# A change to a kernel

A Trainium2 kernel in Tile for eight cores. Each change is traced through the code before it is run; then its result is given, and at the end why.

## The inputs

From the reference program:

~~~python
kernel_name = 'mk_seq_preln_d1_jaxref_r4_86093f'
~~~

The reference program's inputs, by name, type and shape, before any split over the cores:

~~~text
L0_attn_hidden_states: bfloat16 [2, 2048, 256]
L0_attn_Wq: bfloat16 [256, 256]
L0_attn_bq: bfloat16 [256]
L0_attn_Wk: bfloat16 [256, 256]
L0_attn_bk: bfloat16 [256]
L0_attn_Wv: bfloat16 [256, 256]
L0_attn_bv: bfloat16 [256]
L0_attn_Ws: bfloat16 [256, 256]
L0_attn_bs: bfloat16 [256]
L0_ffn_Wg: bfloat16 [256, 8]
L0_ffn_bg: bfloat16 [8]
L0_ffn_W1: bfloat16 [8, 256, 1024]
L0_ffn_b1: bfloat16 [8, 1024]
L0_ffn_W2: bfloat16 [8, 1024, 256]
L0_ffn_b2: bfloat16 [8, 256]
~~~

## The kernel

This version passes the check below.

~~~python
import numpy as np
import concourse.bass as bass
from concourse import mybir
from concourse.masks import make_identity
from concourse.kernels.custom_comms.mesh import tile_mesh_allgather_device
BF = mybir.dt.bfloat16
F32 = mybir.dt.float32
I32 = mybir.dt.int32
AF = mybir.ActivationFunctionType
ALU = mybir.AluOpType
AX = mybir.AxisListType
ET = mybir.EngineType
EPS = 1e-5
LIMIT = 60.0
NE = 8
CAP = 64
def input_shard_spec():
    return {"L0_attn_hidden_states": (None, ("core_a", "core_b", "hbm"), None)}
def kernel(tc, ins, outs):
    nc = tc.nc
    x = ins["L0_attn_hidden_states"]
    out = outs[0]
    V, S, T, G, SY = nc.vector, nc.scalar, nc.tensor, nc.gpsimd, nc.sync
    from contextlib import ExitStack
    es = ExitStack()
    const = es.enter_context(tc.sbuf_pool(name="const", bufs=1))
    work = es.enter_context(tc.sbuf_pool(name="work", bufs=2))
    ppool = es.enter_context(tc.sbuf_pool(name="probs", bufs=4))
    psC = es.enter_context(tc.psum_pool(name="psC", bufs=1))
    psM = es.enter_context(tc.psum_pool(name="psM", bufs=1))
    psS = es.enter_context(tc.psum_pool(name="psS", bufs=3))
    wide, turn = [True], [0]
    def misc(shape, dt=F32):
        turn[0] ^= 1
        if wide[0] and turn[0]:
            return psS.tile(shape, dt, tag="sc", name="scm")
        return psM.tile(shape, dt, tag="m", name="m")
    def score_tile(shape=(128, 2, 512), dt=F32):
        return psS.tile(list(shape), dt, tag="sc", name="sc")
    es.enter_context(tc.manual_schedule(engines={ET.PE, ET.Activation, ET.SP}))
    def after(inst, other, cls=mybir.DependencyClass.NoSync):
        tc.add_manual_dep(
            inst.ins, other.ins.name,
            mybir.DependencyInfo(cls, mybir.DependencyReason.DATA),
            reason="keeps the first exchange ahead")
    wraw = {}
    raws = work.tile([128, 4, 2, 256], BF, tag="h", name="raws", bufs=2)
    xt = [const.tile([128, 2, 256], BF, name=f"xt{b}") for b in range(2)]
    def load_x(b):
        SY.dma_start(out=xt[b][:], in_=x[b].rearrange("(p j) d -> p j d", j=2))
    def load_w(n, eng):
        t = raws[:, len(wraw)]
        eng.dma_start(out=t, in_=ins["L0_attn_" + n].rearrange("(a p) e -> p a e", p=128))
        wraw[n] = t
    load_x(0)
    load_w("Wk", S)
    ident = const.tile([128, 128], BF, name="ident")
    identf = const.tile([128, 128], F32, name="identf")
    make_identity(nc, ident[:])
    KA = const.tile([128, 4, 8, 256], BF, name="KA")
    VA = const.tile([128, 4, 8, 2, 8, 18], BF, name="VA")
    Kg = [KA[:, i] for i in range(4)]
    Vg = [VA[:, i].rearrange("p r j h d -> p r (j h d)") for i in range(4)]
    NK = const.tile([128, 8, 2], F32, name="NK")
    cm = tc.collective(replica_groups=[list(range(8))], shared_outs=Kg + Vg + [NK[:]], sems=9)
    cc = cm.__enter__()
    vraw = const.tile([8, 128], BF, name="vraw")
    V.memset(vraw[:], 0.0)
    for i, n in enumerate(("L0_attn_bq", "L0_attn_bs")):
        G.dma_start(out=vraw[2 * i : 2 * i + 2, :], in_=ins[n].rearrange("(a p) -> a p", p=128))
    load_w("Wv", SY)
    bv_bc = const.tile([128, 256], BF, name="bv_bc")
    SY.dma_start(out=bv_bc[:], in_=ins["L0_attn_bv"][:].partition_broadcast(128))
    load_w("Wq", S)
    load_w("Ws", SY)
    load_x(1)
    hm = np.zeros((128, 20), np.float32)
    for p in range(128):
        hm[p, (p // 16) % 4] = 1.0
    hm[:, 4:12] = np.arange(8)
    for p in range(128):
        hm[p, 12 + p // 16] = 1.0
    hmask = const.tile([128, 20], F32, name="hmask")
    SY.dma_start(out=hmask[:], in_=nc.inline_tensor(hm, name="hm")[:])
    vl = [const.tile([128, 2, 2, 8, 18], BF, name=f"vl{b}") for b in range(2)]
    kl = [const.tile([128, 2, 256], BF, name=f"kl{b}") for b in range(2)]
    for b in range(2):
        V.memset(vl[b][:, :, :, :, 16:18], 1.0)
    hb = const.tile([128, 8], BF, name="hb")
    V.tensor_copy(hb[:], hmask[:, 12:20])
    w1 = const.tile([128, NE, 2, 1024], BF, name="w1")
    w2 = const.tile([128, NE, 8, 256], BF, name="w2")
    vecs = const.tile([128, 128], BF, name="vecs")
    bg_bc = const.tile([128, NE], BF, name="bg_bc")
    wg_bf = const.tile([128, 2, NE], BF, name="wg_bf")
    b2 = const.tile([NE, 256], BF, name="b2")
    pc = np.zeros((128, CAP + 128), np.float32)
    pc[:, :CAP] = np.arange(CAP) + 1
    pc[:, CAP:] = (np.arange(128)[:, None] < np.arange(128)[None, :])
    pcon = const.tile([128, CAP + 128], F32, name="pcon")
    tri = const.tile([128, 128], BF, name="tri")
    one = const.tile([128, 1], BF, name="one")
    V.memset(one[:], 1.0)
    iota = pcon[:, 0:CAP]
    wg = const.tile([128, 2, NE], F32, name="wg")
    def late_loads():
        SY.dma_start(out=vecs[0:64, :], in_=ins["L0_ffn_b1"].rearrange("e (c p) -> (e c) p", p=128))
        SY.dma_start(out=bg_bc[:], in_=ins["L0_ffn_bg"][:].partition_broadcast(128))
        SY.dma_start(out=wg_bf[:], in_=ins["L0_ffn_Wg"].rearrange("(a p) e -> p a e", p=128))
        SY.dma_start(out=b2[:], in_=ins["L0_ffn_b2"][:, :])
        after(G.tensor_copy(wg[:], wg_bf[:]), built[0])
        SY.dma_start(out=pcon[:], in_=nc.inline_tensor(pc, name="pc")[:])
        after(G.tensor_copy(tri[:], pcon[:, CAP:]), built[0])
    def weight_loads(behind):
        for e in range(NE):
            i = SY.dma_start(out=w1[:, e], in_=ins["L0_ffn_W1"][e].rearrange("(a p) f -> p a f", p=128))
            if e == 0:
                after(i, behind, mybir.DependencyClass.Sync)
        for e in range(NE):
            SY.dma_start(out=w2[:, e], in_=ins["L0_ffn_W2"][e].rearrange("(c p) d -> p c d", p=128))
    warm = const.tile([128, 1], F32, name="warm")
    epst = const.tile([128, 1], F32, name="epst")
    V.memset(warm[:], 1.0)
    V.memset(epst[:], EPS)
    S.activation(warm[:], warm[:], AF.Sqrt)
    mhalf = const.tile([128, 1], F32, name="mhalf")
    V.memset(mhalf[:], -0.5)
    def rstd_of(var, tag):
        ve = work.tile([128, 1], F32, tag=tag + "ve", name="ve")
        G.tensor_tensor(ve[:], var, epst[:], ALU.add)
        y = work.tile([128, 1], F32, tag=tag + "y", name="y")
        G.tensor_tensor(y[:], ve[:], mhalf[:], ALU.pow)
        return y
    xnT = [const.tile([128, 2, 256], BF, name=f"xnT{b}") for b in range(2)]
    def ln(b):
        st = work.tile([128, 2, 6], F32, tag="st", name="st")
        mv = work.tile([128, 2, 2], F32, tag="mv", name="mv")
        for j in range(2):
            V.bn_stats(st[:, j, :], xt[b][:, j, :])
        for j in range(2):
            V.bn_aggr(mv[:, j, :], st[:, j, :])
        sd = work.tile([128, 2], F32, tag="sd", name="sd")
        rs = work.tile([128, 2], F32, tag="rs", name="rs")
        if b == 0:
            S.activation(sd[:], mv[:, :, 1], AF.Sqrt, bias=epst[:])
            V.reciprocal(rs[:], sd[:])
        else:
            G.tensor_tensor(sd[:], mv[:, :, 1], epst[:].to_broadcast([128, 2]), ALU.add)
            G.tensor_tensor(rs[:], sd[:], mhalf[:].to_broadcast([128, 2]), ALU.pow)
        return mv, rs
    def ln_apply(b, mv, rs):
        xn = work.tile([128, 2, 256], BF, tag="xn", name="xn")
        for j in range(2):
            V.tensor_scalar(xn[:, j, :], xt[b][:, j, :], mv[:, j, 0:1], rs[:, j : j + 1], ALU.subtract, ALU.mult)
        return xn
    def prep_tr(b, xn):
        ps = misc([128, 2, 256], BF)
        for j in range(2):
            for eb in range(2):
                T.transpose(ps[:, eb, j * 128 : (j + 1) * 128], xn[:, j, eb * 128 : (eb + 1) * 128], ident[:])
        (S.copy if b else V.tensor_copy)(xnT[b][:], ps[:])
    def prep_k(b, rts=(0, 1)):
        for rt in rts:
            ps = misc([128, 256])
            for eb in range(2):
                T.matmul(ps[:], wT["Wk"][:, eb, rt * 128 : (rt + 1) * 128], xnT[b][:, eb, :], start=eb == 0, stop=eb == 1)
            V.tensor_copy(kl[b][:, rt, :], ps[:])
    vps = {}
    def prep_v(b):
        ps = misc([128, 2, 256])
        for j in range(2):
            for eb in range(2):
                T.matmul(ps[:, j, :], xnT[b][:, eb, j * 128 : (j + 1) * 128], wT["Wv"][:, eb, :], start=eb == 0, stop=eb == 1)
        vps[b] = ps
    def prep_v_add(b, rt):
        ps = vps[b]
        V.tensor_tensor(vl[b][:, rt, :, :, 0:16], ps[:, :, rt * 128 : (rt + 1) * 128].rearrange("p j (h d) -> p j h d", d=16),
                        bv_bc[:, rt * 128 : (rt + 1) * 128].rearrange("p (h d) -> p h d", d=16).unsqueeze(1).to_broadcast([128, 2, 8, 16]), ALU.add)
    def exchange(i, dst, src):
        inc = cc.remote_dma_broadcast_einops(dst, src, remote_sem=cc.sems[i], repeat="R p f -> S p R f")
        cc.wait_inc(cc.sems[i], inc, acquire=[dst])
    def send_k(b, r):
        exchange(4 * b + r, Kg[2 * b + r], kl[b][:, r, :])
    def send_v(b, r):
        exchange(4 * b + 2 + r, Vg[2 * b + r], vl[b][:, r].rearrange("p j h d -> p (j h d)"))
    qx = {}
    thq = work.tile([128, 4, 2, 128], BF, tag="h", name="thq", bufs=2)
    def proj(n, c):
        ps = misc([128, 2, 128])
        for rt in range(2):
            for eb in range(2):
                T.matmul(ps[:, rt, :], wT[n][:, eb, rt * 128 : (rt + 1) * 128], xnT[c // 2][:, eb, (c % 2) * 128 : (c % 2 + 1) * 128], start=eb == 0, stop=eb == 1)
        return ps
    def prep_s(c):
        ps = proj("Ws", c)
        for rt in range(2):
            S.activation(thq[:, c, rt, :], ps[:, rt, :], AF.Tanh, bias=hbs[:, rt : rt + 1], scale=0.5)
    def prep_q(c):
        ps = proj("Wq", c)
        q1 = work.tile([128, 2, 128], BF, tag="q1", name="q1", bufs=1)
        s1 = work.tile([128, 2, 128], BF, tag="s1", name="s1", bufs=1)
        cs_ = slice(c * 128, (c + 1) * 128)
        for rt in range(2):
            V.tensor_scalar(q1[:, rt, :], ps[:, rt, :], bq[:, rt : rt + 1], None, ALU.add)
        V.tensor_scalar(s1[:], thq[:, c], 0.05, 1.0, ALU.mult, ALU.add)
        V.tensor_tensor(qs[:, :, cs_], q1[:], s1[:], ALU.mult)
    def build_qx(c):
        t = work.tile([128, 2, 4, 128], BF, tag="qx", name="qx", bufs=2)
        for j in range(4):
            last = V.tensor_scalar(t[:, :, j, :], qs[:, :, c * 128 : (c + 1) * 128], hmask[:, j : j + 1], None, ALU.mult)
        qx[c] = t
        return last
    built = []
    qs = const.tile([128, 2, 512], BF, name="qs")
    slow = const.tile([128, 64, 16], BF, name="slow")
    use = const.tile([128, 1], mybir.dt.uint16, name="use")
    V.memset(use[:], 0)
    V.memset(slow[:], 0.0)
    nk = const.tile([128, 2], F32, name="nk")
    got = []
    def guard_norms():
        sq = work.tile([128, 2, 2, 512], BF, tag="h", name="sq", bufs=2)
        ksq, qsq = [sq[:, 0, :, 256 * b : 256 * b + 256] for b in range(2)], sq[:, 1]
        for b in range(2):
            V.tensor_tensor(ksq[b], kl[b][:], kl[b][:], ALU.mult)
        V.tensor_tensor(qsq, qs[:], qs[:], ALU.mult)
        ps = misc([128, 2, 8, 8])
        for rt in range(2):
            for j in range(4):
                T.matmul(ps[:, 0, 4 * rt + j, :], ksq[j // 2][:, rt, (j % 2) * 128 : (j % 2 + 1) * 128], hb[:], start=True, stop=True)
                T.matmul(ps[:, 1, 4 * rt + j, :], qsq[:, rt, j * 128 : (j + 1) * 128], hb[:], start=True, stop=True)
        V.tensor_reduce(nk[:], ps[:].rearrange("p k a h -> p k (a h)"), AX.X, ALU.max)
        inc = cc.remote_dma_broadcast_einops(NK[:], nk[:], remote_sem=cc.sems[8], repeat="R p f -> S p R f")
        cc.wait_inc(cc.sems[8], inc, acquire=[NK[:]])
        cm.__exit__(None, None, None)
    flag = const.tile([1, 1], I32, name="flag")
    def guard_flag():
        g2 = work.tile([128, 2], F32, tag="g2", name="g2")
        got.append(V.tensor_reduce(g2[:], NK[:].rearrange("p r k -> p k r"), AX.X, ALU.max))
        ps = misc([1, 2, 128])
        for k in range(2):
            T.transpose(ps[:, k, :], g2[:, k : k + 1], identf[:])
        m = work.tile([1, 2], F32, tag="gm", name="gm")
        V.tensor_reduce(m[:], ps[:], AX.X, ALU.max)
        V.tensor_scalar(flag[:], m[:, 0:1], m[:, 1:2], (4.0 * LIMIT) ** 2, ALU.mult, ALU.is_le)
    def load_weights():
        load_wgb()
        weight_loads(got[0])
    def slow_rows(qf, scr, g, h, cj):
        p, pT = scr[:, 0].rearrange("p a f -> p (a f)"), scr[:, 1]
        at_ = bass.ds(g * 16 + cj * 8 + h, 1)
        q = qf[:, at_, :].rearrange("p a s -> p (a s)")
        mx = work.tile([128, 4], F32, tag="mx", name="mx", bufs=1)
        def scores(i):
            ps = misc([128, 512])
            T.matmul(ps[:], q, KA[:, bass.ds(g, 1), 2 * i : 2 * i + 2, :].rearrange("p a r f -> p (a r f)"), start=True, stop=True)
            return ps
        for i in range(4):
            V.tensor_reduce(mx[:, i : i + 1], scores(i)[:], AX.X, ALU.max)
        m1 = work.tile([128, 1], F32, tag="m1", name="m1", bufs=1)
        V.tensor_reduce(m1[:], mx[:], AX.X, ALU.max)
        nm = work.tile([128, 1], F32, tag="nm", name="nm", bufs=1)
        V.tensor_scalar(nm[:], m1[:], -0.25, None, ALU.mult)
        for i in range(4):
            S.activation(p[:, i * 512 : (i + 1) * 512], scores(i)[:], AF.Exp, bias=nm[:], scale=0.25)
        for a in range(2):
            pt = misc([128, 8, 128], BF)
            for i in range(8):
                T.transpose(pt[:, i, :], p[:, (8 * a + i) * 128 : (8 * a + i + 1) * 128], ident[:])
            V.tensor_copy(pT[:, 8 * a : 8 * a + 8, :], pt[:])
        ac = misc([128, 17])
        for i in range(16):
            v = VA[:, bass.ds(g, 1), i // 2, i % 2, bass.ds(h, 1), 0:17]
            T.matmul(ac[:], pT[:, i, :], v.rearrange("p a b d -> p (a b d)"), start=i == 0, stop=i == 15)
        rc = work.tile([128, 1], F32, tag="src", name="src", bufs=1)
        V.reciprocal(rc[:], ac[:, 16:17])
        V.tensor_scalar(slow[:, at_, :].rearrange("p a d -> p (a d)"), ac[:, 0:16], rc[:], None, ALU.mult)
    def guard():
        fast = nc.values_load(flag[0:1, 0:1], min_val=0, max_val=1)
        with tc.If(fast == 0):
            V.memset(use[:], 1)
            qf = work.tile([128, 64, 128], BF, tag="h", name="qf", bufs=2)
            scr = work.tile([128, 2, 16, 128], BF, tag="h", name="scr", bufs=2)
            qv = qf[:].rearrange("p (b r c h) s -> p r h b c s", b=2, r=2, c=2)
            for h in range(8):
                for rt in range(2):
                    V.tensor_scalar(qv[:, rt, h], qs[:, rt, :].rearrange("p (b c s) -> p b c s", b=2, c=2), hmask[:, 12 + h : 13 + h], None, ALU.mult)
            with tc.For_i(0, 4) as g:
                with tc.For_i(0, 8) as h:
                    with tc.For_i(0, 2) as cj:
                        slow_rows(qf, scr, g, h, cj)
    slots = [(c, g, j, rt) for c in range(4) for rt in range(2) for g in range(8) for j in range(2)]
    sc_tiles, p_tiles, accs = {}, {}, {}
    def emit_scores(k):
        c, g, j, rt = slots[k]
        ps = score_tile()
        for rg in range(2):
            sl = slice(64 * rg, 64 * rg + 64)
            T.matmul(ps[:, rg, :], KA[sl, 2 * (c // 2) + rt, g, j * 128 : (j + 1) * 128], qx[c][sl, rt, :, :], start=True, stop=True)
        sc_tiles[k] = ps
    def emit_exp(k):
        p = ppool.tile([128, 2, 512], BF, tag="p", name="p")
        S.activation(p[:], sc_tiles.pop(k)[:], AF.Exp, scale=0.25)
        p_tiles[k] = p
    def emit_ctx(k):
        c, g, j, rt = slots[k]
        if k % 32 == 0:
            accs[c] = psC.tile([128, 16, 17], F32, tag="acc", name="acc")
        p = p_tiles.pop(k)
        for rg in range(2):
            for jj in range(4):
                h = rt * 8 + rg * 4 + jj
                T.matmul(
                    accs[c][:, h, :],
                    p[:, rg, jj * 128 : (jj + 1) * 128],
                    VA[:, 2 * (c // 2) + rt, g, j, h - 8 * rt, 0:17],
                    start=(k % 32 == 0 and rg == 0 and jj == 0),
                    stop=(k % 32 == 31 and rg == 1 and jj == 3),
                    skip_group_check=True,
                )
    x2, x2n, x2b, xf, hpre, lg = {}, {}, {}, {}, {}, {}
    xm = const.tile([128, 4, 2, 128], BF, name="xm")
    wt = const.tile([128, 4, NE], F32, name="wt")
    acc = const.tile([128, 4, 256], F32, name="acc")
    sums = {}
    def post_copy(c):
        sums[c] = work.tile([128, 16, 17], F32, tag="xg", name="cs", bufs=1)
        V.tensor_copy(sums[c][:], accs.pop(c)[:])
    def post_norm(c):
        cs = accs.pop(3) if c == 3 else sums.pop(c)
        rc = work.tile([128, 16], F32, tag="rc", name="rc")
        V.reciprocal(rc[:], cs[:, :, 16])
        t = work.tile([128, 16, 16], F32, tag="x2", name="x2")
        V.tensor_tensor(t[:], cs[:, :, 0:16], rc[:].unsqueeze(2).to_broadcast([128, 16, 16]), ALU.mult)
        tf = t[:].rearrange("p h d -> p (h d)")
        sv = slow[:].rearrange("p (b r c h) d -> p b c r (h d)", b=2, r=2, c=2)
        V.copy_predicated(tf.rearrange("p (r x) -> p r x", r=2), use[:].unsqueeze(2).to_broadcast([128, 2, 128]), sv[:, c // 2, c % 2])
        V.tensor_tensor(tf, tf, xt[c // 2][:, c % 2, :], ALU.add)
        x2[c] = tf
        st = work.tile([128, 6], F32, tag="st2", name="st2")
        V.bn_stats(st[:], tf)
        mv = work.tile([128, 1, 2], F32, tag="mv2", name="mv2")
        V.bn_aggr(mv[:, 0, :], st[:])
        rs = rstd_of(mv[:, 0, 1:2], "m")
        n = work.tile([128, 256], F32, tag="x2n", name="x2n", bufs=1)
        V.tensor_scalar(n[:], tf, mv[:, 0, 0:1], rs[:, 0:1], ALU.subtract, ALU.mult)
        x2n[c] = n
        nb = work.tile([128, 256], BF, tag="x2b", name="x2b", bufs=4)
        G.tensor_copy(nb[:], n[:])
        x2b[c] = nb
    def post_tr(c):
        ps = misc([128, 2, 128])
        for eb in range(2):
            T.transpose(ps[:, eb, :], x2n[c][:, eb * 128 : (eb + 1) * 128], identf[:])
        f = work.tile([128, 2, 128], F32, tag="xf", name="xf", bufs=1)
        V.tensor_copy(f[:], ps[:])
        xf[c] = f
    wgb = const.tile([128, NE, 256], BF, name="wgb")
    wgd = nc.dram_tensor("wg_by_expert", [NE, 256], BF)
    def load_wgb():
        ps = misc([NE, 256], BF)
        for eb in range(2):
            T.transpose(ps[:, eb * 128 : (eb + 1) * 128], wg_bf[:, eb, :], ident[:])
        t = work.tile([NE, 256], BF, tag="h", name="wgt", bufs=2)
        V.tensor_copy(t[:], ps[:])
        i = SY.dma_start(out=wgd[:, :], in_=t[:])
        j = SY.dma_start(out=wgb[:], in_=wgd[:, :].partition_broadcast(128))
        after(j, i, mybir.DependencyClass.Sync)
    def gate_mm(c):
        l = work.tile([128, NE], F32, tag="l", name="l")
        if c == 3:
            ps = misc([128, NE])
            for eb in range(2):
                T.matmul(ps[:], xf[c][:, eb, :], wg[:, eb, :], start=eb == 0, stop=eb == 1)
            V.tensor_tensor(l[:], ps[:], bg_bc[:], ALU.add)
        else:
            for e in range(NE):
                d = work.tile([128, 256], F32, tag="gd", name="gd", bufs=1)
                V.scalar_tensor_tensor(d[:], x2n[c][:], 1.0, wgb[:, e, :], ALU.mult, ALU.mult, accum_out=l[:, e : e + 1])
            V.tensor_tensor(l[:], l[:], bg_bc[:], ALU.add)
        m8 = work.tile([128, 8], F32, tag="m8", name="m8")
        V.max(m8[:], l[:])
        nmd = work.tile([128, 1], F32, tag="nmd", name="nmd")
        V.tensor_scalar(nmd[:], m8[:, 0:1], m8[:, 1:2], -0.5, ALU.add, ALU.mult)
        ix = work.tile([128, 8], mybir.dt.uint32, tag="ix", name="ix")
        V.max_index(ix[:], m8[:], l[:])
        fx = work.tile([128, 2], F32, tag="fx", name="fx")
        V.tensor_copy(fx[:], ix[:, 0:2])
        mk = work.tile([128, NE], F32, tag="mk", name="mk")
        V.tensor_scalar(mk[:], hmask[:, 4:12], fx[:, 0:1], None, ALU.is_equal)
        mb = work.tile([128, NE], BF, tag="mb", name="mb")
        V.scalar_tensor_tensor(mb[:], hmask[:, 4:12], fx[:, 1:2], mk[:], ALU.is_equal, ALU.max)
        lg[c] = (l, nmd, mb)
    def gate_act(c):
        l, nmd, mb = lg[c]
        mk = work.tile([128, NE], F32, tag="mkh", name="mkh")
        G.tensor_scalar(mk[:], mb[:], 0.5, None, ALU.mult)
        ex = work.tile([128, NE], F32, tag="ex", name="ex")
        S.activation(ex[:], l[:], AF.Tanh, bias=nmd[:])
        V.scalar_tensor_tensor(wt[:, c], ex[:], 1.0, mk[:], ALU.add, ALU.mult)
    wbs = {}
    def post_b2(c):
        ps = misc([NE, 128])
        T.transpose(ps[:], wt[:, c], identf[:])
        wb = work.tile([NE, 128], BF, tag="wb", name="wb")
        V.tensor_copy(wb[:], ps[:])
        wbs[c] = wb
    def post_b2b(c):
        ps2 = misc([128, 256])
        T.matmul(ps2[:], wbs[c][:], b2[:], start=True, stop=True)
        V.tensor_tensor(acc[:, c], ps2[:], x2[c], ALU.add)
    obs = {}
    ob01 = const.tile([128, 2, 256], BF, name="ob01")
    pk, xg, hs, ST, ys = {}, {}, {}, {}, {}
    cnt = const.tile([1, 3 * NE], F32, name="cnt")
    cmax = const.tile([1, 2], F32, name="cmax")
    fits = const.tile([1, 1], I32, name="fits")
    def pack_rank(c):
        l, nmd, mb = lg[c]
        pp = misc([128, 2, NE])
        ps, ps2 = pp[:, 0], pp[0:1, 1]
        T.matmul(ps, tri[:], mb[:], start=True, stop=True)
        T.matmul(ps2, one[:], mb[:], start=True, stop=True)
        pos = work.tile([128, NE], F32, tag="pos", name="pos")
        V.scalar_tensor_tensor(pos[:], ps, 1.0, mb[:], ALU.add, ALU.mult)
        P = work.tile([128, NE, CAP], BF, tag="P", name="P", bufs=1)
        V.tensor_tensor(P[:], iota.unsqueeze(1).to_broadcast([128, NE, CAP]), pos[:].unsqueeze(2).to_broadcast([128, NE, CAP]), ALU.is_equal)
        if c < 3:
            V.tensor_copy(cnt[:, c * NE : c * NE + NE], ps2)
        else:
            V.tensor_reduce(cmax[:, 1:2], ps2, AX.X, ALU.max)
            V.tensor_scalar(fits[:], cmax[:, 1:2], cmax[:, 0:1], CAP + 0.5, ALU.max, ALU.is_le)
        if c == 2:
            V.tensor_reduce(cmax[:, 0:1], cnt[:], AX.X, ALU.max)
        pk[c] = P
    def pack_gather(c, ebs=(0, 1)):
        if 0 in ebs:
            xg[c] = work.tile([128, 2, NE * CAP], BF, tag="xg", name="xg", bufs=1)
        t = xg[c]
        for eb in ebs:
            ps = misc([128, NE * CAP])
            T.matmul(ps[:], x2b[c][:, eb * 128 : (eb + 1) * 128], pk[c][:].rearrange("p e s -> p (e s)"), start=True, stop=True)
            V.tensor_copy(t[:, eb, :], ps[:])
    def pack_back(c):
        w = work.tile([128, NE, CAP], BF, tag="Pw", name="Pw", bufs=1)
        G.tensor_tensor(w[:], pk[c][:], wt[:, c].unsqueeze(2).to_broadcast([128, NE, CAP]), ALU.mult)
        ps = misc([128, 4, 128], BF)
        for i in range(4):
            T.transpose(ps[:, i, :], w[:, 2 * i : 2 * i + 2, :].rearrange("p e s -> p (e s)"), ident[:])
        t = work.tile([128, 4, 128], BF, tag="ST", name="ST", bufs=3)
        V.tensor_copy(t[:], ps[:])
        ST[c] = t
    xp, twos = [], []
    last_add = [None]
    def w1_pack(c, e):
        if e == 0:
            if c % 2 == 0:
                two = work.tile([128, NE, 8, 2, CAP], BF, tag="h", name="hs", bufs=2)
                twos.append(two)
                hs[c], hs[c + 1] = two[:, :, :, 0], two[:, :, :, 1]
        if c < 3:
            ps = misc([128, 8, CAP])
        else:
            if e % 2 == 0:
                xp.append(score_tile((128, 2, 8, CAP)))
            ps = xp[-1][:, e % 2]
        for f in range(8):
            for eb in range(2):
                T.matmul(ps[:, f, :], w1[:, e, eb, f * 128 : (f + 1) * 128], xg[c][:, eb, e * CAP : (e + 1) * CAP], start=eb == 0, stop=eb == 1)
        if c < 3:
            V.tensor_tensor(hs[c][:, e], ps[:], b1T[:, e * 8 : e * 8 + 8].unsqueeze(2).to_broadcast([128, 8, CAP]), ALU.add)
        elif e % 2:
            last_add[0] = V.tensor_tensor(hs[c][:, e - 1 : e + 1].rearrange("p e f s -> p (e f) s"), xp[-1][:].rearrange("p e f s -> p (e f) s"),
                            b1T[:, e * 8 - 8 : e * 8 + 8].unsqueeze(2).to_broadcast([128, 16, CAP]), ALU.add)
    def gelu_pack(c, q, n=4, fs=slice(0, 8)):
        v = hs[c][:, n * q : n * q + n, fs]
        S.activation(v, v, AF.Gelu)
    def w2_pack(c, i):
        ps = misc([128, 256])
        for f in range(8):
            for q in range(2):
                T.matmul(ps[64 * q : 64 * q + 64, :], hs[c][:, 2 * i + q, f, :], w2[:, 2 * i + q, f, :], start=f == 0, stop=f == 7)
        y = work.tile([128, 256], BF, tag="ys", name="ys", bufs=6)
        V.tensor_copy(y[:], ps[:])
        ys[c, i] = y
    both = []
    def gelu_both(e):
        v = twos[0][:, e]
        S.activation(v, v, AF.Gelu)
    def w2_both(e):
        ps = misc([128, 256])
        for f in range(8):
            T.matmul(ps[:], twos[0][:, e, f].rearrange("p c s -> p (c s)"), w2[:, e, f, :], start=f == 0, stop=f == 7)
        i, q = divmod(e, 2)
        for c in range(2):
            if q == 0:
                ys[c, i] = work.tile([128, 256], BF, tag="ys", name="ys", bufs=6)
            V.tensor_copy(ys[c, i][64 * q : 64 * q + 64, :], ps[64 * c : 64 * c + 64, :])
    def scatter_both(i):
        if i == 0:
            both.append(psC.tile([128, 2, 256], F32, tag="acc", name="both"))
        for c in range(2):
            T.matmul(both[0][:, c, :], ST[c][:, i, :], ys[c, i][:], start=i == 0 and c == 0, stop=i == 3, skip_group_check=True)
        if i == 3:
            V.tensor_tensor(ob01[:], both[0][:], acc[:, 0:2], ALU.add)
    sps = {}
    def scatter_mm(c, i):
        if i == 0:
            sps[c] = misc([128, 256])
        T.matmul(sps[c][:], ST[c][:, i, :], ys[c, i][:], start=i == 0, stop=i == 3)
    def scatter(c, first=0):
        for i in range(first, 4):
            scatter_mm(c, i)
        ps = sps[c]
        obs[c] = ob01[:, c] if c < 2 else work.tile([128, 256], BF, tag="ob", name="ob", bufs=2)[:]
        V.tensor_tensor(obs[c], ps[:], acc[:, c], ALU.add)
    useD = const.tile([128, 1], mybir.dt.uint16, name="useD")
    obD = const.tile([128, 3, 256], BF, name="obD")
    V.memset(useD[:], 0)
    G.memset(obD[:], 0.0)
    def dense_rows(c, e, h):
        ce = bass.ds(c * NE + e, 1)
        for hf in range(2):
            ps = misc([128, 4, 128])
            for f in range(4):
                for eb in range(2):
                    fs = slice((4 * hf + f) * 128, (4 * hf + f + 1) * 128)
                    T.matmul(ps[:, f, :], w1[:, bass.ds(e, 1), eb, fs].rearrange("p a f -> p (a f)"),
                             xm[:, bass.ds(c, 1), eb, :].rearrange("p a f -> p (a f)"), start=eb == 0, stop=eb == 1)
            V.tensor_tensor(h[:, 4 * hf : 4 * hf + 4, :], ps[:], b1T[:, bass.ds(e * 8 + 4 * hf, 4)].unsqueeze(2).to_broadcast([128, 4, 128]), ALU.add)
        S.activation(h[:], h[:], AF.Gelu)
        ps = misc([128, 256])
        for f in range(8):
            T.matmul(ps[:], h[:, f, :], w2[:, bass.ds(e, 1), f, :].rearrange("p a f -> p (a f)"), start=f == 0, stop=f == 7)
        a = acc[:, bass.ds(c, 1), :].rearrange("p a f -> p (a f)")
        V.scalar_tensor_tensor(a, ps[:], wt[:].rearrange("p c e -> p (c e)")[:, ce], a, ALU.mult, ALU.add)
    def overflow():
        ok = nc.values_load(fits[0:1, 0:1], min_val=0, max_val=1)
        with tc.If(ok == 0):
            V.memset(useD[:], 1)
            h = ppool.tile([128, 8, 128], BF, tag="p", name="p")
            post_b2(3)
            post_b2b(3)
            for c in range(4):
                ps = misc([128, 2, 128], BF)
                for eb in range(2):
                    T.transpose(ps[:, eb, :], x2b[c][:, eb * 128 : (eb + 1) * 128], ident[:])
                V.tensor_copy(xm[:, c], ps[:])
            with tc.For_i(0, 4) as c:
                with tc.For_i(0, NE) as e:
                    dense_rows(c, e, h)
            V.tensor_copy(obD[:], acc[:, 0:3, :])
            V.tensor_copy(x2[3], acc[:, 3])
            V.memset(wt[:, 3], 0.0)
    every = const.tile([128, 8, 512], BF, name="every")
    late = []
    def send(c):
        if c < 2:
            dst, src = every[:], ob01[:].rearrange("p j d -> p (j d)")
            o = out[0].rearrange("(r p j) d -> p r (j d)", r=8, j=2)
        else:
            if not late:
                late.append(work.tile([128, 2, 8, 256], BF, tag="h", name="every23", bufs=2))
            dst, src = late[0][:, c - 2], obs[c]
            o = out[1].rearrange("(r p j) d -> j p r d", r=8, j=2)[c - 2]
        tile_mesh_allgather_device(tc, dst, src, "R p f -> S p R f", replica_groups=[list(range(8))])
        SY.dma_start(out=o, in_=dst)
    def settle01():
        V.copy_predicated(ob01[:].rearrange("p j d -> p (j d)"), useD[:].to_broadcast([128, 512]), obD[:, 0:2, :].rearrange("p j d -> p (j d)"))
        send(0)
    def settle2():
        after(V.copy_predicated(obs[2], useD[:].to_broadcast([128, 256]), obD[:, 2, :]), last_add[0])
        send(2)
    wT = {}
    def weight_T(n, eng):
        ps = score_tile((128, 2, 256), BF)
        for rb in range(2):
            for eb in range(2):
                T.transpose(ps[:, eb, rb * 128 : (rb + 1) * 128], wraw[n][:, rb, eb * 128 : (eb + 1) * 128], ident[:])
        t = const.tile([128, 2, 256], BF, name=n + "T")
        (S.copy if eng is S else V.tensor_copy)(t[:], ps[:])
        wT[n] = t
    hand = tc.manual_schedule(engines={ET.PE, ET.Activation, ET.SP, ET.DVE, ET.Pool})
    hand.__enter__()
    xn0 = ln_apply(0, *ln(0))
    weight_T("Wk", S)
    S.activation(warm[:], warm[:], AF.Exp)
    prep_tr(0, xn0)
    ln1 = ln(1)
    ps = misc([128, 8], BF)
    T.transpose(ps[:], vraw[:], ident[0:8, 0:8])
    vT = const.tile([128, 8], F32, name="vT")
    S.copy(vT[:], ps[:])
    bq = vT[:, 0:2]
    hbs = const.tile([128, 2], F32, name="hbs")
    V.tensor_scalar(hbs[:], vT[:, 2:4], 0.5, None, ALU.mult)
    weight_T("Wq", S)
    weight_T("Ws", S)
    prep_k(0)
    send_k(0, 0)
    weight_T("Wv", S)
    xn1 = ln_apply(1, *ln1)
    prep_s(0)
    prep_q(0)
    built.append(build_qx(0))
    prep_v(0)
    prep_v_add(0, 0)
    send_v(0, 0)
    prep_tr(1, xn1)
    for c in range(1, 4):
        prep_s(c)
    send_k(0, 1)
    prep_v_add(0, 1)
    send_v(0, 1)
    hand.__exit__(None, None, None)
    emit_scores(0)
    emit_scores(1)
    late_loads()
    after(G.tensor_copy(identf[:], ident[:]), built[0])
    b1T = const.tile([128, 64], F32, name="b1T")
    def load_b1():
        ps = misc([128, 64], BF)
        T.transpose(ps[:], vecs[0:64, :], ident[0:64, 0:64])
        V.tensor_copy(b1T[:], ps[:])
    bg = {}
    def at(k, f, *a):
        bg.setdefault(k, []).append((f, a))
    at(3, prep_k, 1, (0,))
    at(3, send_k, 1, 0)
    at(5, prep_k, 1, (1,))
    at(5, send_k, 1, 1)
    at(7, prep_v, 1)
    for r in range(2):
        at(7, prep_v_add, 1, r)
        at(7, send_v, 1, r)
    for c in range(1, 4):
        at(7 + 2 * c, prep_q, c)
        at(c * 32 - 6, build_qx, c)
    at(26, load_b1)
    at(17, guard_norms)
    at(22, guard_flag)
    at(22, load_weights)
    at(28, guard)
    for c in range(3):
        k0 = (c + 1) * 32
        at(k0 + 1, post_norm, c)
        at(k0 + 1, gate_mm, c)
        at(k0 + 11, pack_rank, c)
        at(k0 + 12, gate_act, c)
        at(k0 + 13, pack_gather, c, (0,))
        at(k0 + 15, pack_gather, c, (1,))
        w1_at = [k0 + 17 + 2 * e for e in range(NE)]
        if c < 2:
            at(k0 + 35, pack_back, c)
            at(k0 + 37, post_b2, c)
            at(k0 + 39, post_b2b, c)
        else:
            at(k0 + 16, post_b2, c)
            at(k0 + 21, pack_back, c)
            at(k0 + 27, post_b2b, c)
            w1_at = [k0 + i for i in (17, 19, 23, 25, 29, 31)]
        for e, k in enumerate(w1_at):
            at(k, w1_pack, c, e)
    zero = const.tile([128, 256], BF, name="zero")
    V.memset(zero[:], 0.0)
    def keep_clock(c):
        for i in range(2):
            T.matmul(accs[c][:, 0:16, 0:16], zero[:, 0:128], zero[:], start=False, stop=False, skip_group_check=True)
    def fill_clock(n):
        ps = misc([128, 256])
        for i in range(n):
            T.matmul(ps[:], zero[:, 0:128], zero[:], start=i == 0, stop=i == n - 1)
    for c in range(4):
        for k in range(c * 32 + 4, c * 32 + 16, 2):
            if c:
                at(k, keep_clock, c)
    wide[0] = False
    for b in range(64):
        k = 2 * b
        emit_exp(k)
        if b < 63:
            emit_scores(k + 2)
            emit_scores(k + 3)
        emit_exp(k + 1)
        edge = k % 32 == 0
        if b:
            if edge:
                emit_ctx(k - 1)
                post_copy(k // 32 - 1)
        for f, a in bg.get(k, []):
            f(*a)
        if b and not edge:
            emit_ctx(k - 1)
        emit_ctx(k)
        for f, a in bg.get(k + 1, []):
            f(*a)
    emit_ctx(127)
    wide[0] = True
    post_norm(3)
    for e in range(NE):
        gelu_both(e)
    w1_pack(2, 6)
    w1_pack(2, 7)
    fill_clock(4)
    for e in range(3):
        w2_both(e)
    post_tr(3)
    w2_both(3)
    gate_mm(3)
    gate_act(3)
    for i in range(4):
        gelu_pack(2, i, 2)
    w2_both(4)
    scatter_both(0)
    w2_both(5)
    pack_rank(3)
    scatter_both(1)
    w2_both(6)
    pack_gather(3)
    scatter_both(2)
    w2_both(7)
    overflow()
    scatter_both(3)
    settle01()
    for e in range(NE):
        w1_pack(3, e)
        if e % 2:
            gelu_pack(3, e // 2, 2)
    for i in range(4):
        w2_pack(2, i)
    post_b2(3)
    pack_back(3)
    scatter(2)
    post_b2b(3)
    settle2()
    for i in range(3):
        w2_pack(3, i)
    scatter_mm(3, 0)
    scatter_mm(3, 1)
    w2_pack(3, 3)
    scatter(3, 2)
    send(3)
    es.close()
~~~

## The check

Each version is built for the chip and then run in the instruction-level simulator with its race detector on. The run must end, and the outputs must be finite and agree with the reference within bounds. A version can fail by a data race, a semaphore race, a deadlock, NaN or inf, wrong values, a read of memory that it has not written, or a refusal by the build. The simulator fills memory that was never written with NaN and refuses most reads of bytes that still belong to an earlier tile. Tile gives a tile its slot at its first write; tiles of one tag take their slots in the order in which the code first writes them, while other ready work may be reordered; a deadlock over slots is found when the kernel is built. The race detector takes semaphore waits and drains, with what follows from them, as order. Queue order serves between TensorE's matmuls and transposes, except in the row-tile case below; on another engine it does not order a compute instruction's write after an earlier compute instruction's read, whatever the distance. It also counts as data races, when nothing orders them, two engines on one PSUM bank and 32-partition quadrant, reads included; two matmuls from different row tiles of one tiling mode into one bank and quadrant; and two Pool instructions in which different Q7 cores both read or both write the same 16 partitions, the cores being counted from each operand's start partition. A wait on an engine's compute instruction covers its earlier compute instructions. Most reads of SBUF or PSUM bytes last written under another tensor's name are refused, padding included.

## Change 1, to the kernel above

~~~diff
--- before.py
+++ after.py
@@ -441,15 +441,25 @@
             ps = misc([128, NE * CAP])
             T.matmul(ps[:], x2b[c][:, eb * 128 : (eb + 1) * 128], pk[c][:].rearrange("p e s -> p (e s)"), start=True, stop=True)
             V.tensor_copy(t[:, eb, :], ps[:])
+    Pwb = KA[:, 1, 4:8, :].rearrange("p a f -> p (a f)").rearrange("p (e c s) -> p e c s", e=NE, c=2)
+    STb = KA[:, 1, 0:4, :].rearrange("p a f -> p (a f)").rearrange("p (e t) -> p e t", e=NE)
+    def pack_weigh(c):
+        w = Pwb[:, :, c, :] if c < 2 else work.tile([128, NE, CAP], BF, tag="Pw", name="Pw", bufs=1)[:]
+        G.tensor_tensor(w, pk[c][:], wt[:, c].unsqueeze(2).to_broadcast([128, NE, CAP]), ALU.mult)
+        return w
     def pack_back(c):
-        w = work.tile([128, NE, CAP], BF, tag="Pw", name="Pw", bufs=1)
-        G.tensor_tensor(w[:], pk[c][:], wt[:, c].unsqueeze(2).to_broadcast([128, NE, CAP]), ALU.mult)
+        w = pack_weigh(c)
         ps = misc([128, 4, 128], BF)
         for i in range(4):
             T.transpose(ps[:, i, :], w[:, 2 * i : 2 * i + 2, :].rearrange("p e s -> p (e s)"), ident[:])
-        t = work.tile([128, 4, 128], BF, tag="ST", name="ST", bufs=3)
+        t = work.tile([128, 4, 128], BF, tag="ST", name="ST", bufs=2)
         V.tensor_copy(t[:], ps[:])
         ST[c] = t
+    def pack_back_both(h):
+        ps = misc([128, 4, 128], BF)
+        for i in range(4):
+            T.transpose(ps[:, i, :], Pwb[:, 4 * h + i].rearrange("p c s -> p (c s)"), ident[:])
+        V.tensor_copy(STb[:, 4 * h : 4 * h + 4, :], ps[:])
     xp, twos = [], []
     last_add = [None]
     def w1_pack(c, e):
@@ -483,7 +493,6 @@
         y = work.tile([128, 256], BF, tag="ys", name="ys", bufs=6)
         V.tensor_copy(y[:], ps[:])
         ys[c, i] = y
-    both = []
     def gelu_both(e):
         v = twos[0][:, e]
         S.activation(v, v, AF.Gelu)
@@ -491,18 +500,14 @@
         ps = misc([128, 256])
         for f in range(8):
             T.matmul(ps[:], twos[0][:, e, f].rearrange("p c s -> p (c s)"), w2[:, e, f, :], start=f == 0, stop=f == 7)
-        i, q = divmod(e, 2)
-        for c in range(2):
-            if q == 0:
-                ys[c, i] = work.tile([128, 256], BF, tag="ys", name="ys", bufs=6)
-            V.tensor_copy(ys[c, i][64 * q : 64 * q + 64, :], ps[64 * c : 64 * c + 64, :])
-    def scatter_both(i):
-        if i == 0:
-            both.append(psC.tile([128, 2, 256], F32, tag="acc", name="both"))
-        for c in range(2):
-            T.matmul(both[0][:, c, :], ST[c][:, i, :], ys[c, i][:], start=i == 0 and c == 0, stop=i == 3, skip_group_check=True)
-        if i == 3:
-            V.tensor_tensor(ob01[:], both[0][:], acc[:, 0:2], ALU.add)
+        V.tensor_copy(KA[:, 0, e, :], ps[:])
+    def scatter_both():
+        ps = misc([128, 2, 256])
+        for e in range(NE):
+            for c in range(2):
+                sl = slice(64 * c, 64 * c + 64)
+                T.matmul(ps[:, c, :], STb[sl, e, :], KA[sl, 0, e, :], start=e == 0 and c == 0, stop=e == NE - 1, skip_group_check=True)
+        V.tensor_tensor(ob01[:], ps[:], acc[:, 0:2], ALU.add)
     sps = {}
     def scatter_mm(c, i):
         if i == 0:
@@ -651,7 +656,10 @@
         at(k0 + 15, pack_gather, c, (1,))
         w1_at = [k0 + 17 + 2 * e for e in range(NE)]
         if c < 2:
-            at(k0 + 35, pack_back, c)
+            at(k0 + 34, pack_weigh, c)
+            if c:
+                at(k0 + 35, pack_back_both, 0)
+                at(k0 + 41, pack_back_both, 1)
             at(k0 + 37, post_b2, c)
             at(k0 + 39, post_b2b, c)
         else:
@@ -711,16 +719,13 @@
     for i in range(4):
         gelu_pack(2, i, 2)
     w2_both(4)
-    scatter_both(0)
     w2_both(5)
     pack_rank(3)
-    scatter_both(1)
     w2_both(6)
     pack_gather(3)
-    scatter_both(2)
     w2_both(7)
     overflow()
-    scatter_both(3)
+    scatter_both()
     settle01()
     for e in range(NE):
         w1_pack(3, e)
~~~

### Trace

1. Hunks, in order.
 - `Pwb` and `STb` become views of `KA[:, 1, 4:8]` and `KA[:, 1, 0:4]`. `pack_weigh` writes the weighted one-hots on Pool: into `Pwb` for c < 2, into tag `Pw` otherwise. Tag `ST` goes from 3 buffers to 2. `pack_back_both(h)` transposes four experts into a `misc` PSUM tile and copies them to `STb`.
 - The list `both` goes away.
 - `w2_both(e)` copies its whole PSUM result to `KA[:, 0, e, :]` instead of two half tiles of `ys`. `scatter_both` becomes one call of 16 matmuls with K = 64 into one `misc([128, 2, 256])`; its earlier tile came from `psC`, tag `acc`.
 - The schedule places `pack_weigh` at k0+34 and `pack_back_both` at k0+35 and k0+41 when c = 1.
 - In the tail, the four `scatter_both(i)` calls become one, after `overflow()`.

2. Shapes of the views. `KA` is [128, 4, 8, 256]. `KA[:, 1, 4:8, :]` holds 4·256 = 1024 elements per partition, and 8·2·64 = 1024. `KA[:, 1, 0:4, :]` holds 1024 = 8·128. The two halves do not overlap. `Pwb[:, :, c, :]` is [128, 8, 64], as are `pk[c]` and the broadcast `wt`. `Pwb[:, 4 * h + i]` flattens to [128, 128]. The shapes close.

3. Does the reuse of `KA` destroy keys still needed? `emit_scores` reads `KA[sl, 2 * (c // 2) + rt, ...]`, so indices 0 and 1 serve c = 0, 1, slots 0 to 63. Slots 62 and 63 are emitted at b = 30, k = 60. The first `pack_weigh(0)` stands at 32+34 = 66. `slow_rows` reads `KA` with a dynamic g inside `guard`, placed at 28. `w2_both` writes index 0 only in the tail. The accesses go through the one tile `KA`, so the write-after-read dependencies are tracked. Closed by slot 66 > 60.

4. Could a remote write still land in `KA[:, 0]` or `KA[:, 1]`? Those are the targets of `send_k(0, 0)` and `send_k(0, 1)`, each followed by `cc.wait_inc(cc.sems[i], inc, acquire=[dst])`. Each is sent once, and the later exchanges of kl[1] go to indices 2 and 3. The score reads of indices 0 and 1 already depend on those waits. The tail gathers use `every` and `late`. Closed.

5. Who writes `STb` and `Pwb` before their reads? `pack_weigh(0)` is at 66 and `pack_weigh(1)` at 64+34 = 98. `pack_back_both(0)` at 99 reads experts 0 to 3 for both c, and `pack_back_both(1)` at 105 reads 4 to 7. Both columns c of `Pwb` are then written under the name `KA`. `wt[:, 0]` comes from `gate_act` at 44 and `wt[:, 1]` at 76. Closed.

6. Does `P`, with `bufs=1`, deadlock? `pk[0]` is made at 43, read by the gathers at 45 and 47 and by `pack_weigh` at 66; `pack_rank(1)` takes the slot at 75. `pk[1]` is last read at 98 and `pack_rank(2)` comes at 107. No cycle. `ST` with two buffers now holds only c = 2 and c = 3. `ys` is used only by `w2_pack`: eight tiles over six slots, with `scatter(2)` reading the first four before `w2_pack(3, i)` begins. No cycle.

7. Engines and operands. `G.tensor_tensor` has SBUF operands only, all starting at partition 0, so each Q7 core stays on its own 16 partitions. `V.tensor_copy(KA[:, 0, e, :], ps[:])` reads fp32 PSUM and writes bf16 SBUF, [128, 256] on both sides. The transposes write bf16 with innermost runs of 128. Legal.

8. Values. In `w2_both`, `twos[0][:, e, f]` flattens to (c s), so row 64c+s of `KA[:, 0, e]` is slot s of chunk c. A transpose of `Pwb[:, e]` puts the same (c s) on partitions and tokens on the free axis. With `sl = slice(64 * c, 64 * c + 64)`, each matmul contracts over the 64 slots of its own chunk. The arithmetic agrees with the removed code.

9. The new matmuls' place in the array: `T.matmul(ps[:, c, :], STb[sl, e, :], KA[sl, 0, e, :], ...)`. For e = 0, c = 0, both operands start at partition 0 with 64 rows; for c = 1, at partition 64. The Trainium skill's TensorE page says the row position follows the start partition of `lhsT` and `rhs`. So c = 0 and c = 1 are two different row tiles of one 64-row tiling mode, each with M = 128 output columns, hence all four quadrants.

10. The destination. `misc([128, 2, 256])` in fp32 is 2·256·4 = 2048 bytes per partition, exactly one bank, and `ps[:, 0, :]` and `ps[:, 1, :]` are its lower and upper 1024 bytes. `wide[0]` is True here, so the tile comes from `psS` or `psM` by the parity of `turn`; either gives one bank for these bytes. Do the two chunks therefore write one bank and quadrant from different row tiles? Yes: (e, c) = (0,0) and (0,1), then (1,0), and so on in alternation to (7,0) and (7,1).

11. Is there anything that orders them? The 16 matmuls are issued on TensorE with no reader between them. Their waits, if any, are on DVE's copies into `KA` and `STb`, which were emitted before the first of them; a wait on DVE does not make one matmul wait for another. Queue order serves between TensorE's matmuls and transposes except across row tiles of one tiling mode in one bank and quadrant. The Trainium skill's PSUM page says that different row tiles may not access the same bank at once, that software must synchronise them, and that on trn2 such writes raised the collision error. Disjoint columns do not help, since the rule goes by bank and quadrant.

12. Contrast with code that also splits rows: `emit_scores` uses `sl = slice(64 * rg, 64 * rg + 64)` but writes `ps[:, rg, :]` of a (128, 2, 512) fp32 tile, 2048 bytes per `rg`, so each row tile has its own bank. `w2_pack` splits output partitions, which makes column tiles in different quadrants with full rows. The removed `scatter_both` used K = 128, with no row split. The suspicion does not close on either comparison.

13. The accumulate flags: `start` is set only for e = 0, c = 0, and clears the bank's bits; c = 1's first write would then overwrite its own columns. In queue order the sums are right, so wrong values are not expected first. `overflow()` comes before the addition of `acc`, as it did before `i == 3`, and `obD` still replaces the rows when needed.

14. Weighing. Space shrinks, the views are sound, slots do not lock, and values agree. The one fault lies in `scatter_both`: adjacent matmuls from row tiles 0 and 64 into one PSUM bank and the same quadrants, unordered, on every run and on every schedule since the loop always alternates c. The forecast is a data race reported on that bank.

Verdict before the run: it fails with a data race (chance of passing: 4 in 100).

### Result

The version failed with a data race.

~~~text
concourse.bass_interp.WorkerRaceCondition: Worker process crashed during simulation: 1 (exit code 1), 2 (exit code 1), 3 (exit code 1), 4 (exit code 1), 5 (exit code 1), 6 (exit code 1), 7 (exit code 1), 8 (exit code 1)
Worker 1 raised bass_rust.PsumBankConflict: PSUM bank conflict (core 0): PE WRITE(m_3263) and the earlier PE WRITE(m_3263) both use PSUM bank 1, partitions 0-31, and nothing orders them: the earlier instruction is PE instruction #3793 and engine PE is only synchronized with PE instructions through #3791. PSUM collision: two Tensor Engine matmuls from different row tiles (stationary operands at SBUF partitions 0 and 64, tiling mode 64x128) write the same PSUM bank quadrant (partitions 0-127 and 0-127) without ordering. The PE array runs different row tiles of one tiling mode concurrently; on tr [cut]
Prior Instruction I-3264 :  PE Matmult wait:S[PE_88]>=1966 out=[dt.float32@m_3263_set:[[512, 128], [1, 256]]] in=[dt.bfloat16@KA_125_set:[[8192, 64], [1, 256]], dt.bfloat16@KA_125_set+2048:[[8192, 64], [1, 128]]] start_tensor_calc=True stop_tensor_calc=False tile_size=(64, 128) tile_position=(0, 0) ldweights=False  layer=timed_kernel
Current Instruction I-3265 :  PE Matmult out=[dt.float32@m_3263_set+256:[[512, 128], [1, 256]]] in=[dt.bfloat16@KA_125_set+524288:[[8192, 64], [1, 256]], dt.bfloat16@KA_125_set+526336:[[8192, 64], [1, 128]]] start_tensor_calc=False stop_tensor_calc=False tile_size=(64, 128) tile_position=(64, 0) ldweights=False  layer=timed_kernel
Prior Instruction Traceback:
File "kernel.py", line 728, in kernel
scatter_both()
File "kernel.py", line 509, in scatter_both
T.matmul(ps[:, c, :], STb[sl, e, :], KA[sl, 0, e, :], start=e == 0 and c == 0, stop=e == NE - 1, skip_group_check=True)
~~~

## Trying a fix

Steps 9 to 11 found this: I-3264 and I-3265, at tile positions (0, 0) and (64, 0), write m_3263 and m_3263+256 in bank 1. PE #3793 is ordered only through #3791. Each row tile needs its own bank with its own start; `score_tile()` supplies two banks.

~~~diff
--- before.py
+++ after.py
@@ -503,10 +503,10 @@
         V.tensor_copy(KA[:, 0, e, :], ps[:])
     def scatter_both():
-        ps = misc([128, 2, 256])
+        ps = score_tile()
         for e in range(NE):
             for c in range(2):
                 sl = slice(64 * c, 64 * c + 64)
-                T.matmul(ps[:, c, :], STb[sl, e, :], KA[sl, 0, e, :], start=e == 0 and c == 0, stop=e == NE - 1, skip_group_check=True)
-        V.tensor_tensor(ob01[:], ps[:], acc[:, 0:2], ALU.add)
+                T.matmul(ps[:, c, 0:256], STb[sl, e, :], KA[sl, 0, e, :], start=e == 0, stop=e == NE - 1, skip_group_check=True)
+        V.tensor_tensor(ob01[:], ps[:, :, 0:256], acc[:, 0:2], ALU.add)
     sps = {}
     def scatter_mm(c, i):
~~~

Each `c` keeps to one 2048-byte bank, so row tiles 0 and 64 never share one, and `start=e == 0` clears each bank once. The existing `sc` tag already has this size, so PSUM does not grow. The addition releases the slot before `w1_pack(3, e)` needs all three. Dropping the `misc` call shifts the parity of `turn` for later tiles, back to that of the passing kernel. A fault hidden behind the first remains the main risk. Chance of passing: 90 in 100.

The patched version passed the check.

The run confirms that one bank per row tile removes the conflict and that no second fault stopped this check; the patched version was not run on a chip. The patch cures the fault and adds no wait between the two row tiles. It keeps the whole change and gives up only half of each bank in a two-bank `sc` slot. `emit_scores` already splits rows this way, and no other printed place needs mending.

## Why change 1 failed

The rule that decides is the check's own: queue order serves between TensorE instructions except across row tiles of one tiling mode, and a collision goes by bank and quadrant, whatever the columns. Before the change, `scatter_both` contracted over all 128 partitions, so it had no row split.

A chip would be harmed: the Trainium skill's page on PSUM reports error 1004 for such writes at four or more fp32 columns per matmul, and these write 256.

The trace in hindsight. The forecast was right, and steps 9 to 11 decided it. Step 12 names the safe pattern, a bank per `rg` in `emit_scores`, which the patched version adopts. Step 11 is false in "Their waits, if any, are on DVE's copies into `KA` and `STb`": the first matmul of the pair prints `wait:S[PE_88]>=1966`, a semaphore named for PE. That wait stands before both matmuls and orders nothing between them, so the step's conclusion holds. The patched version keeps the `KA` views and the `ST` count and passes, which also settles the doubts of steps 3 to 8 for the simulator on the paths that this run executed.

To carry over. When a matmul's contraction is split into row slices at different start partitions, compute the bytes of the output tile and check whether two row tiles write one PSUM bank and quadrant. If they do, give each row tile its own bank, or put a wait on the earlier matmul before the later one; disjoint columns of one bank are not enough.
